# A change to a kernel

A Trainium2 kernel in Tile. Each change is traced through the code before it is run; then its result is given, and at the end why.

## The inputs

From the reference program:

~~~python
kernel_name = 'mk_conv_preact_d4_conv_nchw64_d9e0af'
~~~

The reference program's inputs, by name, type and shape:

~~~text
x: float32 [16, 64, 128, 128]
L0_conv_conv_w: float32 [64, 64]
L2_conv_W: float32 [64, 64, 3, 3]
L2_conv_b: float32 [64]
L3_conv_w_bin: float32 [64, 64, 3, 3]
L3_conv_w1x1: float32 [64, 64, 1, 1]
L3_conv_b1x1: float32 [64]
L3_conv_gamma: float32 [64]
L3_conv_beta: float32 [64]
~~~

## The kernel

This version passes the check below.

~~~python
from contextlib import ExitStack
import numpy as np
import concourse.bass as bass
import concourse.tile as tile
from concourse import mybir
from concourse._compat import with_exitstack
F32 = mybir.dt.float32
AF = mybir.ActivationFunctionType
ALU = mybir.AluOpType
AX = mybir.AxisListType
B, C, H, W = 16, 64, 128, 128
P = 128
HW = H * W
HH = H // 2
NP = H // 2
R = 8
NS = HH // R
EARLY = 3
CP = 4
GN_EPS = 1e-5
BN_EPS = 1e-5
TO_SLOTS = [(0, 0, 1, 0), (0, 1, 0, 0), (0, 1, 1, 1), (1, 0, 0, 1), (1, 0, 1, 2), (1, 1, 0, 2)]
TO_PAIRS = [(0, 0, 0, 1), (0, 0, 1, 0), (0, 1, 0, 0), (1, 0, 1, 2), (1, 1, 0, 2), (1, 1, 1, 1)]
PLANE = NP * W
NAMES = [("I", P), ("same", P), ("hsame", P), ("gavg", P), ("gmean", P), ("g2", P), ("bnavg", P), ("Id", C), ("q", 1),
         ("keep0", 1), ("keep1", 1), ("lower", 1), ("upper", 1)]
AT = {}
K_END = 0
for _n, _w in NAMES:
    AT[_n] = (K_END, K_END + _w)
    K_END += _w
class InOrder:
    def __init__(self, tc, engine):
        self.tc, self.engine = tc, engine
    def __getattr__(self, name):
        call = getattr(self.engine, name)
        def ordered(*args, **kwargs):
            return self.tc.keep_in_program_order(call(*args, **kwargs))
        return ordered
def constants():
    k = np.zeros((P, K_END), np.float32)
    p = np.arange(P)
    ch = p % C
    def put(name, a):
        k[:, AT[name][0]:AT[name][1]] = a
    same = ch[:, None] == ch[None, :]
    pair = ch[:, None] // 2 == ch[None, :] // 2
    put("I", np.eye(P))
    put("same", same)
    put("hsame", 0.5 * same)
    put("gavg", 0.25 * pair)
    put("gmean", pair / (2.0 * HW))
    put("g2", (ch[:, None] // 2 == p[None, :] // 4) / (2.0 * HW))
    put("bnavg", (ch[:, None] == (p // 2)[None, :]) / (B * HW))
    put("Id", ch[:, None] == np.arange(C)[None, :])
    put("q", 0.25)
    c2 = p // 2
    put("keep0", (~((c2 >= C // 4) & (c2 < C // 2)))[:, None])
    put("keep1", (~(c2 < C // 4))[:, None])
    put("lower", (p < C)[:, None])
    put("upper", (p >= C)[:, None])
    return k
@with_exitstack
def tile_kernel(ctx: ExitStack, tc: tile.TileContext, x, cw_h, w2_t, b2, wbin_t, w1_t, b1, gamma, beta, consts, out):
    nc = tc.nc
    pe, dve, act, sp = (InOrder(tc, e) for e in (nc.tensor, nc.vector, nc.scalar, nc.sync))
    PSUM = bass.MemoryType.PSUM
    cpool = ctx.enter_context(tc.tile_pool(name="cpool", bufs=1))
    dram = ctx.enter_context(tc.tile_pool(name="dram", bufs=1, space=bass.MemoryType.DRAM))
    small = ctx.enter_context(tc.tile_pool(name="small", bufs=4))
    kc = cpool.tile([P, K_END], F32, name="kc")
    nc.sync.dma_start(kc, consts)
    def k(name):
        return kc[:, AT[name][0]:AT[name][1]]
    def load_const(src, shape, name):
        t = cpool.tile(shape, F32, name=name)
        nc.sync.dma_start(t, src)
        return t
    cwh = load_const(cw_h, [P, C], "cwh")
    b2_sb = load_const(b2, [P, 1], "b2_sb")
    b1_sb = load_const(b1, [P, 1], "b1_sb")
    gamma_sb = load_const(gamma, [P, 1], "gamma_sb")
    beta_sb = load_const(beta, [P, 1], "beta_sb")
    bn_sum = cpool.tile([P, B * NS], F32, name="bn_sum")
    bn_sq = cpool.tile([P, B * NS], F32, name="bn_sq")
    x2_d = [dram.tile([W + 2 * C * PLANE + W], F32, name=f"x2_d{b}") for b in range(B)]
    x3_d = [dram.tile([C * HW], F32, name=f"x3_d{b}") for b in range(B)]
    y_d = [dram.tile([C * HW], F32, name=f"y_d{b}") for b in range(B)]
    def flat(ap):
        return ap.rearrange("p j w -> p (j w)")
    def halves(d, h, r0, n):
        v = d[0:C * HW].rearrange("(c r) -> c r", r=HW)
        return v[:, (h * HH + r0) * W:(h * HH + r0 + n) * W]
    def pairs(d, s):
        return d.rearrange("(c j s w) -> c j s w", j=NP, s=2, w=W)[:, :, s, :]
    def planes(d, shift=0):
        return d[W + shift:W + shift + 2 * C * PLANE].rearrange("(p j w) -> p j w", j=NP, w=W)
    with ExitStack() as ph:
        wpool = ph.enter_context(tc.tile_pool(name="wpool", bufs=1))
        xin = ph.enter_context(tc.tile_pool(name="xin", bufs=2))
        work = ph.enter_context(tc.tile_pool(name="work", bufs=2))
        ring = ph.enter_context(tc.tile_pool(name="ring", bufs=2))
        stp = ph.enter_context(tc.tile_pool(name="stp", bufs=2))
        ps_two = ph.enter_context(tc.tile_pool(name="ps_two", bufs=2, space=PSUM))
        ps_one = ph.enter_context(tc.tile_pool(name="ps_one", bufs=1, space=PSUM))
        ps_po = ph.enter_context(tc.tile_pool(name="ps_po", bufs=1, space=PSUM))
        ps_g = ph.enter_context(tc.tile_pool(name="ps_g", bufs=1, space=PSUM))
        ps_sm = ph.enter_context(tc.tile_pool(name="ps_sm", bufs=1, space=PSUM))
        def sv(name, n=1):
            return small.tile([P, n], F32, tag=name, name=name)
        bank = ps_sm.tile([P, 512], F32, name="bank")
        turn = [0]
        def sm(n, rows=P):
            if n > 8:
                return bank[0:rows, P:P + n]
            turn[0] = (turn[0] + 1) % 16
            return bank[0:rows, 8 * turn[0]:8 * turn[0] + n]
        xw = wpool.tile([P, W // 2, C + 1, 2], F32, name="xw")
        nc.gpsimd.memset(xw[:, :, C, :], 1.0)
        xh = wpool.tile([P, 3, R + 2, W + 2], F32, name="xh")
        nc.gpsimd.memset(xh, 0.0)
        junk = wpool.tile([P, R * W], mybir.dt.bfloat16, name="junk")
        wbd = wpool.tile([P, P], F32, name="wbd")
        nc.gpsimd.memset(wbd, 0.0)
        w2 = wpool.tile([P, 3, 3, P], F32, name="w2")
        w3 = wpool.tile([P, 3, 3, P], F32, name="w3")
        nc.gpsimd.memset(w2, 0.0)
        nc.gpsimd.memset(w3, 0.0)
        w2_d = dram.tile([C, 2, 2, 3, P], F32, name="w2_d")
        nc.scalar.dma_start(w2_d.rearrange("c s j k o -> (c s) (j k o)"), w2[:, 0:2].rearrange("p j k o -> p (j k o)"))
        for slot, i, o, ky in TO_SLOTS:
            nc.scalar.dma_start(w2_d[:, i, slot, :, o * C:(o + 1) * C], w2_t[:, ky])
        nc.scalar.dma_start(w2[:, 0:2].rearrange("p j k o -> p (j k o)"), w2_d.rearrange("c s j k o -> (c s) (j k o)"))
        wr = wpool.tile([P, 2, 3, P], F32, name="wr")
        nc.gpsimd.memset(wr, 0.0)
        nc.vector.tensor_copy(wr[:, 0, :, C:P], w2[:, 0, :, C:P])
        nc.vector.tensor_copy(wr[:, 1, :, 0:C], w2[:, 1, :, 0:C])
        w0 = wpool.tile([P, P], F32, name="w0")
        nc.gpsimd.memset(w0, 0.0)
        wb = work.tile([P, R + 1, W + 2], F32, tag="u", name="wb")
        wb = flat(wb)[0:C, 0:9 * C].rearrange("p (y x c) -> p y x c", y=3, x=3)
        w1 = work.tile([P, R, W + 2], F32, tag="e", name="w1", bufs=1)[0:C, 0, 0:C]
        nc.scalar.dma_start(wb, wbin_t)
        nc.scalar.dma_start(w1, w1_t)
        for ky in range(3):
            pw = sm(3 * C, rows=C).rearrange("p (k c) -> p k c", k=3)
            for kx in range(3):
                nc.tensor.matmul(pw[:, kx, :], wb[:, ky, kx, :], w1, start=True, stop=True)
            for slot, i, o, kk in TO_PAIRS:
                if kk == ky:
                    nc.vector.tensor_copy(w3[i * C:(i + 1) * C, slot, :, o * C:(o + 1) * C], pw)
        for w in (w2, w3):
            nc.vector.tensor_add(w[:, 2], w[:, 0], w[:, 1])
        chains = []
        def tick():
            for c in list(chains):
                if next(c, chains) is chains:
                    chains.remove(c)
        def rstd(mE, eps):
            me = sv("me", 2)
            dve.tensor_copy(me, mE)
            nv = sv("nv")
            dve.scalar_tensor_tensor(nv, me[:, 0:1], me[:, 0:1], me[:, 1:2], op0=ALU.mult, op1=ALU.subtract)
            var = sv("var")
            dve.tensor_scalar(var, nv, -1.0, eps, op0=ALU.mult, op1=ALU.add)
            yield
            sd = sv("sd")
            act.activation(sd, var, AF.Sqrt)
            yield
            r0 = sv("r0")
            dve.reciprocal(r0, sd)
            e = sv("e")
            dve.scalar_tensor_tensor(e, var, r0, r0, op0=ALU.mult, op1=ALU.mult)
            dve.tensor_scalar(e, e, -0.5, 1.5, op0=ALU.mult, op1=ALU.add)
            r = sv("r")
            dve.tensor_mul(r, r0, e)
            return r, me[:, 0:1]
        def coefficients(st, avg, put):
            s2 = sv("s2", 2)
            dve.tensor_reduce(s2, st, axis=AX.X, op=ALU.add)
            pm = sm(2)
            pe.matmul(pm, k(avg), s2, start=True, stop=True)
            yield
            r, mean = yield from rstd(pm, GN_EPS)
            co = sv("co", 2)
            dve.tensor_copy(co[:, 0:1], r)
            dve.scalar_tensor_tensor(co[:, 1:2], mean, -1.0, r, op0=ALU.mult, op1=ALU.mult)
            put(co)
        lead = {}
        def gram_chain(b, pg):
            gs = stp.tile([P, C + 1], F32, tag="gs", name=f"gs_{b}", bufs=1)
            dve.tensor_copy(gs, pg)
            gd = sm(C + 1)
            pe.matmul(gd, k("same"), gs, start=True, stop=True)
            yield
            g = stp.tile([P, C + 1], F32, tag="g", name=f"g_{b}", bufs=1)
            dve.tensor_scalar_mul(g, gd, 1.0 / HW)
            mu = g[:, C:C + 1]
            st = sv("st0", 2)
            dve.tensor_copy(st[:, 0:1], mu)
            junk0 = stp.tile([P, C], F32, tag="junk0", name=f"junk0_{b}", bufs=1)
            dve.scalar_tensor_tensor(
                junk0, g[:, 0:C], 1.0, k("Id"), op0=ALU.mult, op1=ALU.mult, accum_out=st[:, 1:2]
            )
            pm = sm(2)
            pe.matmul(pm, k("gavg"), st, start=True, stop=True)
            yield
            r, mean = yield from rstd(pm, GN_EPS)
            vv = sv("vv", 5)
            dve.tensor_scalar_mul(vv[:, 0:1], mu, -1.0)
            dve.tensor_sub(vv[:, 1:2], mu, mean)
            dve.tensor_copy(vv[:, 2:3], mu)
            dve.tensor_sub(vv[:, 3:4], mu, mean)
            dve.tensor_scalar_mul(vv[:, 4:5], mean, -1.0)
            pr = sm(2 * P, rows=2)
            pe.matmul(pr[:, 0:P], vv[:, 0:2], k("hsame"), start=True, stop=True)
            pe.matmul(pr[:, P:2 * P], vv[:, 2:4], k("hsame"), start=True, stop=True)
            yield
            rw = stp.tile([2, 2 * P], F32, tag="rw", name=f"rw_{b}", bufs=1)
            dve.tensor_copy(rw, pr)
            yield
            pc = sm(C)
            pe.matmul(pc, rw[:, 0:P], rw[:, P:P + C], start=True, stop=True)
            yield
            cs = stp.tile([P, 2, C], F32, tag="cs", name=f"cs_{b}", bufs=1)
            for s in range(2):
                dve.tensor_add(cs[:, s, :], pc, g[:, 0:C])
            rc = stp.tile([P, C], F32, tag="rc", name=f"rc_{b}", bufs=1)
            dve.tensor_scalar(rc, cwh, r, 0.5, op0=ALU.mult, op1=ALU.mult)
            csf = cs.rearrange("p s c -> p (s c)")
            pq = sm(C)
            pe.matmul(pq, csf, rc, start=True, stop=True)
            yield
            r2 = sv("r2")
            dve.tensor_mul(r2, r, r)
            for s in range(2):
                rows = slice(s * C, (s + 1) * C)
                dve.tensor_scalar_mul(wbd[rows, rows], pq[rows], r2[rows])
            ad = stp.tile([P, C], F32, tag="ad", name=f"ad_{b}", bufs=1)
            dve.scalar_tensor_tensor(ad, pq, r2, k("Id"), op0=ALU.mult, op1=ALU.add)
            abd = stp.tile([P, P], F32, tag="abd", name=f"abd_{b}", bufs=EARLY + 3)
            dve.tensor_add(abd, wbd, k("I"))
            yield
            pd = sm(C + 3)
            pe.matmul(pd[:, 0:C], csf, ad, start=True, stop=True)
            pe.matmul(pd[:, C:C + 2], abd, vv[:, 2:4], start=True, stop=True)
            pe.matmul(pd[:, C + 2:C + 3], wbd, vv[:, 4:5], start=True, stop=True)
            yield
            pp = stp.tile([P, 2, C], F32, tag="pp", name=f"pp_{b}", bufs=1)
            for s in range(2):
                dve.tensor_mul(pp[:, s, :], pd[:, 0:C], ad)
            av = sv("av", 3)
            dve.tensor_copy(av, pd[:, C:C + 3])
            pk = sm(1)
            pe.matmul(pk, pp.rearrange("p s c -> p (s c)"), k("q"), start=True, stop=True)
            yield
            bias = sv("bias")
            dve.tensor_copy(bias, av[:, 2:3])
            st1 = sv("st1", 2)
            dve.tensor_add(st1[:, 0:1], av[:, 0:1], bias)
            t = sv("t1")
            dve.scalar_tensor_tensor(t, av[:, 1:2], av[:, 1:2], pk, op0=ALU.mult, op1=ALU.subtract)
            dve.scalar_tensor_tensor(
                st1[:, 1:2], st1[:, 0:1], st1[:, 0:1], t, op0=ALU.mult, op1=ALU.subtract
            )
            pm = sm(2)
            pe.matmul(pm, k("gavg"), st1, start=True, stop=True)
            yield
            r, mean = yield from rstd(pm, GN_EPS)
            co = stp.tile([P, 4], F32, tag="co1", name=f"co1_{b}", bufs=EARLY + 3)
            dve.tensor_copy(co[:, 0:1], r)
            dve.tensor_sub(co[:, 1:2], bias, mean)
            dve.tensor_mul(co[:, 1:2], co[:, 1:2], r)
            dve.reciprocal(co[:, 2:3], r)
            dve.tensor_copy(co[:, 3:4], mean)
            lead[b] = abd, co
        class Gram:
            first, last = 0, NS + 1
            def __init__(self, b):
                self.b, self.xr, self.w = b, {}, 0
            def at(self, i, q):
                b = self.b
                CG = C // 8
                if i < NS:
                    if i % 2 == 0 and q == 0:
                        for m in range(i + 2 if i else 0, min(i + 4, NS)):
                            t = xin.tile([P, CG, W], F32, tag="xr", name=f"xr_{b}_{m}", bufs=4)
                            sp.dma_start(t, x[b].rearrange("c h w -> h c w")[:, m * CG:(m + 1) * CG, :])
                            self.xr[m] = t
                    if i % 2 == 1 and q == 3:
                        for m in (i - 1, i):
                            act.copy(
                                xw[:, :, m * CG:(m + 1) * CG, :].rearrange("p w c t -> p c w t"),
                                self.xr.pop(m).rearrange("p c (w t) -> p c w t", t=2),
                            )
                    return
                n = 4 * (i - NS) + q
                if n == 0:
                    self.pg = ps_g.tile([P, CP, W], F32, tag="g", name=f"pg_{b}")[:, 0, 0:C + 1]
                for _ in range(22 if n < 4 else 20 if n < 6 else 0):
                    w = self.w
                    s = w % 2
                    pe.matmul(
                        self.pg[s * C:(s + 1) * C, :], xw[:, w // 2, 0:C, s], xw[:, w // 2, :, s],
                        start=(w < 2), stop=(w >= W - 2),
                    )
                    self.w += 1
                if n == 6:
                    chains.append(gram_chain(b, self.pg))
        lo, hi = slice(0, C), slice(C, P)
        coefs2, coefs3 = {}, {}
        class Front:
            first, last = -3, NS
            def __init__(self, b):
                self.b, self.xs, self.po, self.x2 = b, {}, {}, {}
                self.st = stp.tile([P, 2, NS], F32, tag="st2", name=f"st2_{b}")
            def chunk(self, i):
                return xh[:, (self.b * NS + i) % 3]
            def normalized(self, dst, src, rows=slice(0, P)):
                act.activation(dst, src, AF.Identity, bias=self.co[rows, 1:2], scale=self.co[rows, 0:1])
            def load(self, i):
                b = self.b
                t = xin.tile([P, R, W], F32, tag="x", name=f"x_{b}_{i}")
                for h in range(2):
                    sp.dma_start(flat(t[h * C:(h + 1) * C]), halves(x[b].rearrange("c h w -> (c h w)"), h, i * R, R))
                self.xs[i] = t
            def mix(self, i, g):
                po = ps_po.tile([P, CP, W], F32, tag="po", name=f"po_{self.b}_{i}_{g}")
                pe.matmul(po, self.abd, self.xs[i][:, g * CP:(g + 1) * CP, :], start=True, stop=True)
                self.po[i, g] = po
            def prepare(self, i, g):
                po = self.po[i, g]
                self.normalized(self.chunk(i)[:, 1 + g * CP:1 + (g + 1) * CP, 1:1 + W], po)
                if g == 0 and i > 0:
                    self.normalized(self.chunk(i - 1)[:, R + 1, 1:1 + W], po[:, 0, :])
                if g == 1 and i + 1 < NS:
                    self.normalized(self.chunk(i + 1)[:, 0, 1:1 + W], po[:, CP - 1, :])
            def at(self, i, q):
                b = self.b
                if q == 0:
                    if i == -3:
                        self.xe = xin.tile([P, W], F32, tag="xe", name=f"xe_{b}", bufs=1)
                        sp.dma_start(self.xe[lo], x[b][:, HH, :])
                        sp.dma_start(self.xe[hi], x[b][:, HH - 1, :])
                        sp.dma_start(x2_d[b][0:W].rearrange("(p w) -> p w", p=1), w0[0:1, 0:W])
                    if i + 3 < NS:
                        self.load(i + 3)
                    if -1 <= i < NS - 1:
                        self.prepare(i + 1, 1)
                    if 1 <= i:
                        self.store(i - 1)
                        act.activation(
                            junk.rearrange("p (j w) -> p j w", w=W), self.x2.pop(i - 1), AF.Square,
                            accum_out=self.st[:, 1, i - 1:i],
                        )
                    if i == NS:
                        chains.append(coefficients(self.st, "g2", lambda co: coefs2.update({b: co})))
                if q == 1 and -2 <= i < NS - 2:
                    if i == -2:
                        self.abd, self.co = lead.pop(b)
                        self.pe = ps_g.tile([P, CP, W], F32, tag="g", name=f"pe_{b}")[:, 0, :]
                        pe.matmul(self.pe, self.abd, self.xe, start=True, stop=True)
                    self.mix(i + 2, 0)
                if q == 2:
                    if i == -2:
                        nc.gpsimd.memset(self.chunk(0)[lo, 0, :], 0.0)
                        self.normalized(self.chunk(0)[hi, 0, 1:1 + W], self.pe[hi], hi)
                        self.pel = small.tile([P, W], F32, tag="pel", name=f"pel_{b}", bufs=1)
                        self.normalized(self.pel[lo], self.pe[lo], lo)
                    if i == NS - 2:
                        nc.gpsimd.memset(self.chunk(NS - 1)[hi, R + 1, :], 0.0)
                        act.copy(self.chunk(NS - 1)[lo, R + 1, 1:1 + W], self.pel[lo])
                if 0 <= i < NS:
                    self.sobel(i, q)
                if q == 2 and -2 <= i < NS - 2:
                    self.prepare(i + 2, 0)
                if q == 3 and -2 <= i < NS - 2:
                    self.mix(i + 2, 1)
                    self.xs.pop(i + 2)
            def sobel(self, i, q):
                b = self.b
                v = self.chunk(i)
                if q == 0:
                    self.u = work.tile([P, R + 1, W + 2], F32, tag="u", name=f"u_{b}_{i}")
                    self.e = work.tile([P, R, W + 2], F32, tag="e", name=f"e_{b}_{i}", bufs=1)
                    dve.scalar_tensor_tensor(
                        self.u, v[:, 1:R + 2, :], 3.0, v[:, 0:R + 1, :], op0=ALU.mult, op1=ALU.add
                    )
                    dve.tensor_sub(self.e, v[:, 2:R + 2, :], v[:, 0:R, :])
                h, p = self.u[:, 0:R, :], self.e[:, :, 0:W + 1]
                gx, gy = h[:, :, 0:W], p[:, :, 0:W]
                if q == 1:
                    dve.scalar_tensor_tensor(h, h, 3.0, self.u[:, 1:R + 1, :], op0=ALU.mult, op1=ALU.add)
                    dve.scalar_tensor_tensor(p, self.e[:, :, 1:W + 2], 3.0, p, op0=ALU.mult, op1=ALU.add)
                    dve.tensor_sub(gx, h[:, :, 2:W + 2], gx)
                if q == 2:
                    act.activation(gx, gx, AF.Abs)
                    dve.scalar_tensor_tensor(gy, gy, 3.0, p[:, :, 1:W + 1], op0=ALU.mult, op1=ALU.add)
                if q == 3:
                    act.activation(gy, gy, AF.Abs)
                    x2 = gx
                    dve.scalar_tensor_tensor(
                        x2, v[:, 1:1 + R, 1:1 + W], self.co[:, 2:3], gx, op0=ALU.mult, op1=ALU.add
                    )
                    dve.scalar_tensor_tensor(
                        x2, gy, self.co[:, 3:4], x2, op0=ALU.add, op1=ALU.add, accum_out=self.st[:, 0, i:i + 1]
                    )
                    self.x2[i] = x2
            def store(self, i):
                d = planes(x2_d[self.b]).rearrange("(c s) j w -> c s j w", s=2)
                for h in range(2):
                    for s in range(2):
                        j0 = (h * HH + i * R) // 2
                        sp.dma_start(
                            d[:, s, j0:j0 + R // 2, :],
                            self.x2[i][h * C:(h + 1) * C].rearrange("p (j s) w -> p s j w", s=2)[:, s],
                        )
        def by_parity(t):
            v = t[:, 0:R, :].rearrange("p (j s) w -> p s j w", s=2)
            return v[:, 0], v[:, 1]
        def difference(tag, t, b, i, n=R):
            d = ring.tile([P, CP, W], F32, tag=tag, name=f"{tag}_{b}_{i}")
            even, odd = by_parity(t)
            after = t[:, 1:R + 1, :].rearrange("p (j s) w -> p s j w", s=2)[:, 1]
            m = n // 2
            dve.tensor_sub(d[:, 0:m], after[:, 0:m], odd[:, 0:m])
            dve.tensor_sub(even[:, 0:m], even[:, 0:m], odd[:, 0:m])
            return d
        def products(p, wts, srcs):
            n = 0
            for kx in (1, 0, 2):
                o0, o1 = (0, W) if kx == 1 else (1, W) if kx == 0 else (0, W - 1)
                for wt, src in zip(wts, srcs):
                    pe.matmul(
                        p[:, :, o0:o1], wt[:, kx, :], src[:, :, o0 + kx - 1:o1 + kx - 1],
                        start=(n == 0), stop=(n == 3 * len(wts) - 1),
                    )
                    n += 1
        def shared(p, wt, t, m=CP):
            products(p[:, 0:m], [wt[:, 2]], [by_parity(t)[1][:, 0:m]])
        def own(p, n, wt, t, d, m=CP):
            products(p[:, 0:m], [wt[:, n]], [(d if n else by_parity(t)[0])[:, 0:m]])
        tiles3 = {}
        class Layer2:
            first, last = -2, NS
            def __init__(self, b):
                self.b, self.v, self.d, self.res, self.p = b, {}, {}, {}, {}
                self.st = stp.tile([P, 2, NS], F32, tag="st3", name=f"st3_{b}")
                tiles3[b] = []
            def load(self, i):
                b = self.b
                t = ring.tile([P, R + 1, W], F32, tag="v2", name=f"v2_{b}_{i}", bufs=3)
                parts = [(i * R, 0, R + 1)] if i + 1 < NS else [(i * R, 0, R), (0, R, 1)]
                for p0, p1, shift in ((0, P // 4, 1), (P // 4, P // 2, -1), (P // 2, P, 0)):
                    for j, at, n in parts:
                        sp.dma_start(flat(t[p0:p1, at:at + n]), flat(planes(x2_d[b], shift)[p0:p1, j:j + n, :]))
                self.v[i] = t
            def load_residual(self, i):
                b = self.b
                t = ring.tile([P, R, W], F32, tag="xr2", name=f"xr2_{b}_{i}")
                src = planes(x2_d[b]).rearrange("(c s) j w -> c s j w", s=2)
                sp.dma_start(flat(t[hi]), flat(src[:, 1, i * R:(i + 1) * R, :]))
                parts = [(i * R + 1, 0, R)] if i + 1 < NS else [(i * R + 1, 0, R - 1), (0, R - 1, 1)]
                for j, at, n in parts:
                    sp.dma_start(flat(t[lo, at:at + n]), flat(src[:, 0, j:j + n, :]))
                self.res[i] = t
            def store(self, i):
                d, t = x3_d[self.b], tiles3[self.b][i]
                for s in range(2):
                    v = pairs(d, 1)[:, i * R:(i + 1) * R, :].rearrange("c (n s) w -> c s n w", s=2)
                    sp.dma_start(v[:, s], t[hi, s])
                for s in range(2):
                    j = i * R + 1 + s
                    m = CP if i + 1 < NS or s == 0 else CP - 1
                    if j + 2 * m <= NP:
                        v = pairs(d, 0)[:, j:j + 2 * m, :].rearrange("c (n s) w -> c s n w", s=2)[:, 0]
                    else:
                        v = pairs(d, 0)[:, j - 1:j - 1 + 2 * m, :].rearrange("c (n s) w -> c s n w", s=2)[:, 1]
                    sp.dma_start(v, t[lo, s, 0:m])
                if i + 1 == NS:
                    sp.dma_start(pairs(d, 0)[:, 0:1, :], t[lo, 1, CP - 1:CP])
            def at(self, i, q):
                b = self.b
                closing = i + 1 == NS
                m = CP - 1 if closing else CP
                if q == 0:
                    if i + 2 < NS:
                        self.load(i + 2)
                    if 1 <= i:
                        x3 = tiles3[b][i - 1]
                        two = self.p.pop(i - 1)[0]
                        dve.scalar_tensor_tensor(
                            x3.rearrange("p s j w -> p (s j w)"), two.rearrange("p s j w -> p (s j w)"), 1.0,
                            x3.rearrange("p s j w -> p (s j w)"), op0=ALU.mult, op1=ALU.add,
                            accum_out=self.st[:, 0, i - 1:i],
                        )
                if q == 1:
                    if -1 <= i < NS - 1:
                        self.load_residual(i + 1)
                    if 1 <= i:
                        act.activation(
                            junk, tiles3[b][i - 1].rearrange("p s j w -> p (s j w)"), AF.Square,
                            accum_out=self.st[:, 1, i - 1:i],
                        )
                    if i == NS:
                        chains.append(coefficients(self.st, "gmean", lambda co: coefs3.update({b: co})))
                if q == 2:
                    if -1 <= i < NS - 1:
                        if i == -1:
                            self.co = coefs2.pop(b)
                        t = self.v[i + 1]
                        act.activation(t, t, AF.Identity, bias=self.co[:, 1:2], scale=self.co[:, 0:1])
                        act.mul(t[:, :, 0:1], t[:, :, 0:1], k("keep0"))
                        act.mul(t[:, :, W - 1:W], t[:, :, W - 1:W], k("keep1"))
                    if 0 <= i < NS:
                        t = self.v[i]
                        one = ps_one.tile([P, CP, W], F32, tag="one", name=f"one2_{b}_{i}")
                        two = ps_two.tile([P, 2, CP, W], F32, tag="two", name=f"two2_{b}_{i}")
                        self.p[i] = two, one
                        shared(one, w2, t, m)
                        if closing:
                            pe.matmul(one[:, m, :], w0, t[:, R, :], start=True, stop=True)
                        own(two[:, 0], 0, w2, t, None, m)
                        if closing:
                            products(
                                two[:, 0, m:CP], [w2[:, 0], w2[:, 1]], [t[:, R - 2:R - 1, :], t[:, R - 1:R, :]]
                            )
                    if 1 <= i:
                        self.store(i - 1)
                if q == 3:
                    if -1 <= i < NS - 1:
                        self.d[i + 1] = difference("d2", self.v[i + 1], b, i + 1, R if i + 2 < NS else R - 2)
                    if 0 <= i < NS:
                        t = self.v.pop(i)
                        two, one = self.p[i]
                        own(two[:, 1], 1, w2, t, self.d.pop(i), m)
                        if closing:
                            products(
                                two[:, 1, m:CP], [wr[:, 0], wr[:, 1]], [t[:, R - 1:R, :], t[:, R:R + 1, :]]
                            )
                        x3 = ring.tile([P, 2, CP, W], F32, tag="x3", name=f"x3_{b}_{i}", bufs=NS + 2)
                        tiles3[b].append(x3)
                        for s, res in enumerate(by_parity(self.res.pop(i))):
                            dve.scalar_tensor_tensor(x3[:, s], one, b2_sb, res, op0=ALU.add, op1=ALU.add)
        class Layer3:
            first, last = -1, NS
            def __init__(self, b):
                self.b, self.v, self.d, self.p, self.y = b, {}, {}, {}, {}
            def prepare(self, i):
                b, tiles = self.b, tiles3[self.b]
                t = ring.tile([P, R + 1, W], F32, tag="v3", name=f"v3_{b}_{i}")
                self.v[i] = t
                def norm(dst, src, co):
                    act.activation(dst, src, AF.Identity, bias=co[:, 1:2], scale=co[:, 0:1])
                if i == 0:
                    self.co = coefs3.pop(b)
                    self.edge = {}
                    for half in ("lower", "upper"):
                        self.edge[half] = sv(f"edge_{half}", 2)
                        dve.tensor_scalar_mul(self.edge[half], self.co, k(half))
                    norm(t[:, 0, :], tiles[NS - 1][:, 1, CP - 1, :], self.edge["lower"])
                else:
                    norm(t[:, 0, :], tiles[i - 1][:, 1, CP - 1, :], self.co)
                v = t[:, 1:R + 1, :].rearrange("p (n s) w -> p s n w", s=2)
                norm(v[:, 0], tiles[i][:, 0], self.co)
                m = CP if i + 1 < NS else CP - 1
                norm(v[:, 1, 0:m], tiles[i][:, 1, 0:m], self.co)
                if m < CP:
                    norm(t[:, R, :], tiles[i][:, 1, m, :], self.edge["upper"])
            def at(self, i, q):
                b = self.b
                n = b * NS + i
                if q == 0 and 0 <= i < NS:
                    t = self.v[i]
                    one = ps_one.tile([P, CP, W], F32, tag="one", name=f"one3_{b}_{i}")
                    two = ps_two.tile([P, 2, CP, W], F32, tag="two", name=f"two3_{b}_{i}")
                    self.p[i] = two, one
                    shared(one, w3, t)
                    own(two[:, 0], 0, w3, t, None)
                if q == 1:
                    if 0 <= i < NS:
                        two, one = self.p[i]
                        own(two[:, 1], 1, w3, self.v.pop(i), self.d.pop(i))
                        self.c = ring.tile([P, CP * W], F32, tag="c3", name=f"c3_{b}_{i}", bufs=1)
                        act.activation(self.c, flat(one), AF.Identity, bias=b1_sb)
                    if i + 1 < NS:
                        self.prepare(i + 1)
                    if 1 <= i:
                        y = self.y.pop(i - 1)
                        for s in range(2):
                            for z in range(2):
                                v = pairs(y_d[b], s)[:, (i - 1) * R:i * R, :].rearrange("c (n z) w -> c z n w", z=2)
                                sp.dma_start(v[:, z], y[s * C:(s + 1) * C, z])
                if q == 2:
                    if 0 <= i < NS:
                        y = ring.tile([P, 2, CP, W], F32, tag="y", name=f"y_{b}_{i}")
                        self.y[i] = y
                        two = self.p.pop(i)[0].rearrange("p s j w -> p s (j w)")
                        dve.scalar_tensor_tensor(
                            y.rearrange("p s j w -> p s (j w)"), two, 1.0,
                            self.c.unsqueeze(1).to_broadcast([P, 2, CP * W]),
                            op0=ALU.mult, op1=ALU.add, accum_out=bn_sum[:, n:n + 1],
                        )
                    if i + 1 < NS:
                        self.d[i + 1] = difference("d3", self.v[i + 1], b, i + 1)
                if q == 3 and 0 <= i < NS:
                    act.activation(
                        junk, self.y[i].rearrange("p s j w -> p (s j w)"), AF.Square, accum_out=bn_sq[:, n:n + 1]
                    )
        starts = ((Layer3, 36), (Layer2, 26), (Front, 15))
        live = {}
        def run(stage, b, i, q):
            if 0 <= b < B and stage.first <= i <= stage.last:
                if (stage, b) not in live:
                    live[stage, b] = stage(b)
                live[stage, b].at(i, q)
        pace = {}
        at = 0
        for b in range(B):
            half = 1 <= b <= 2 * EARLY
            pace[b] = at, 2 if half else 1
            at += NS // 2 if half else NS
        for step in range(8 * (B - 1) + 36 + NS + 1):
            for q in range(4):
                for stage, at in starts:
                    for b in range(B):
                        run(stage, b, step - at - NS * b, q)
                for b in range(B):
                    at, n = pace[b]
                    for m in range(n):
                        v = 4 * n * (step - at) + n * q + m
                        run(Gram, b, v // 4, v % 4)
                tick()
        while chains:
            tick()
    ps_sm = ctx.enter_context(tc.tile_pool(name="ps_bn", bufs=1, space=PSUM))
    mv = cpool.tile([P, 2], F32, name="mv")
    dve.tensor_reduce(mv[:, 0:1], bn_sum, axis=AX.X, op=ALU.add)
    dve.tensor_reduce(mv[:, 1:2], bn_sq, axis=AX.X, op=ALU.add)
    pm = ps_sm.tile([P, 2], F32, name="pm_bn")
    pe.matmul(pm, k("bnavg"), mv, start=True, stop=True)
    me = cpool.tile([P, 2], F32, name="me_bn")
    dve.tensor_copy(me, pm)
    var = cpool.tile([P, 1], F32, name="var_bn")
    dve.scalar_tensor_tensor(var, me[:, 0:1], me[:, 0:1], me[:, 1:2], op0=ALU.mult, op1=ALU.subtract)
    dve.tensor_scalar(var, var, -1.0, BN_EPS, op0=ALU.mult, op1=ALU.add)
    sd = cpool.tile([P, 1], F32, name="sd_bn")
    act.activation(sd, var, AF.Sqrt)
    r0 = cpool.tile([P, 1], F32, name="r0_bn")
    dve.reciprocal(r0, sd)
    e = cpool.tile([P, 1], F32, name="e_bn")
    dve.scalar_tensor_tensor(e, var, r0, r0, op0=ALU.mult, op1=ALU.mult)
    dve.tensor_scalar(e, e, -0.5, 1.5, op0=ALU.mult, op1=ALU.add)
    sc = cpool.tile([P, 1], F32, name="sc")
    dve.tensor_mul(sc, r0, e)
    dve.tensor_mul(sc, sc, gamma_sb)
    sh = cpool.tile([P, 1], F32, name="sh")
    dve.tensor_mul(sh, me[:, 0:1], sc)
    dve.tensor_sub(sh, beta_sb, sh)
    io = ctx.enter_context(tc.tile_pool(name="io", bufs=6))
    N = 16 * W
    NQ = HH * W // N
    parts = [(b, q) for b in range(B) for q in range(NQ)]
    loaded = {}
    def whole(d, q):
        return d.rearrange("(p n) -> p n", p=P)[:, q * N:(q + 1) * N]
    def fetch(n):
        if n < len(parts):
            b, q = parts[n]
            yt = io.tile([P, N], F32, tag="yt", name=f"yt_{b}_{q}")
            sp.dma_start(yt, whole(y_d[b], q))
            rt = io.tile([P, N], F32, tag="rt", name=f"rt_{b}_{q}")
            sp.dma_start(rt, whole(x3_d[b], q))
            loaded[n] = yt, rt
    for n in range(4):
        fetch(n)
    for n, (b, q) in enumerate(parts):
        fetch(n + 4)
        yt, rt = loaded.pop(n)
        act.activation(yt, yt, AF.Relu, bias=sh, scale=sc)
        dve.scalar_tensor_tensor(rt, yt, 255.0, rt, op0=ALU.min, op1=ALU.add)
        sp.dma_start(whole(out[b].rearrange("c h w -> (c h w)"), q), rt)
def kernel(x, L0_conv_conv_w, L2_conv_W, L2_conv_b, L3_conv_w_bin, L3_conv_w1x1, L3_conv_b1x1, L3_conv_gamma,
           L3_conv_beta):
    import concourse.bacc as bacc
    from concourse.bass_utils import run_bass_kernel_spmd
    def laid(a):
        return np.ascontiguousarray(a)
    def both(a):
        return laid(np.tile(np.asarray(a).reshape(C, -1), (2, 1)))
    def twice(a):
        return laid(np.repeat(np.asarray(a).reshape(C, -1), 2, axis=0))
    given = {
        "x": laid(x),
        "cw_h": both(np.asarray(L0_conv_conv_w).T),
        "w2_t": laid(np.asarray(L2_conv_W).transpose(1, 2, 3, 0)),
        "b2": both(L2_conv_b),
        "wbin_t": laid(np.asarray(L3_conv_w_bin).transpose(0, 2, 3, 1)),
        "w1_t": laid(np.asarray(L3_conv_w1x1).reshape(C, C).T),
        "b1": both(L3_conv_b1x1),
        "gamma": twice(L3_conv_gamma),
        "beta": twice(L3_conv_beta),
        "consts": constants(),
    }
    nc = bacc.Bacc("TRN2", target_bir_lowering=False, num_devices=1)
    args = {
        n: nc.dram_tensor(f"in_{n}", a.shape, mybir.dt.from_np(a.dtype), kind="ExternalInput").ap()
        for n, a in given.items()
    }
    out = nc.dram_tensor("out_0", (B, C, H, W), F32, kind="ExternalOutput").ap()
    with tile.TileContext(nc) as tc:
        tile_kernel(tc, **args, out=out)
    res = run_bass_kernel_spmd(nc, [{f"in_{n}": a for n, a in given.items()}], core_ids=[0])
    return res.results[0]["out_0"]
~~~

## The check

Each version is built for the chip and then run in the instruction-level simulator with its race detector on. The run must end, and the outputs must be finite and agree with the reference within bounds. A version can fail by a data race, a semaphore race, a deadlock, NaN or inf, wrong values, a read of memory that it has not written, or a refusal by the build. The simulator fills memory that was never written with NaN and refuses most reads of bytes that still belong to an earlier tile. Tile gives a tile its slot at its first write; tiles of one tag take their slots in the order in which the code first writes them, while other ready work may be reordered; a deadlock over slots is found when the kernel is built.

## Change 1, to the kernel above

~~~diff
--- before.py
+++ after.py
@@ -619,7 +619,7 @@
         for b in range(B):
             half = 1 <= b <= 2 * EARLY
             pace[b] = at, 2 if half else 1
-            at += NS // 2 if half else NS
+            at += NS // 2 if half else NS if b else NS + 2
         for step in range(8 * (B - 1) + 36 + NS + 1):
             for q in range(4):
                 for stage, at in starts:
~~~

### Trace

1. The diff has one hunk, the advance of `at` in the `pace` loop. `b = 0` now adds `NS + 2` instead of `NS`. This moves the issue time of `Gram(b)` for `b >= 1`, and with it tags `xr`, `g` (PSUM `ps_g`), `abd`, `co1`, `gs`, the small tags, the tile `xw` and the shared `bank`. No shape or pool size changes.

2. Schedule by hand, with `NS = HH // R = 8`. The expression parses as 4 for `half`, else 8 for `b > 0`, else 10. Before: b0 at 0, b1..b6 at 8, 12, ..., 28, b7 at 32, b15 at 96. After: b0 at 0, b1..b6 at 10, 14, 18, 22, 26, 30, b7 at 34, b8 at 42, b15 at 98. `Gram(15)` ends at step 107 and the loop runs 165 steps, so no Gram is cut off.

3. Is `xw` overwritten while still being read? `Gram(0)` issues matmuls at n = 0..5: 88 at step 8 and 40 at step 9 (q 0, 1). Formerly `Gram(1)` reached v = 7 (i = 1, q = 3) at step 8 q 3 and copied channels 0..15 of image 1 into `xw` before those last 40 matmuls. That mixed a small part of a statistic; the stated pass of the old code shows it stayed inside the bounds. Now that copy comes at v = 7 from step 10, so step 10 q 3, after all 128 matmuls. For the half-pace ones, matmuls end at v = 37 while the successor is at v = 5, below 7. `Gram(6)` reads `xw` at step 34 and `Gram(7)` copies at step 35 q 3. The change removes an overlap and adds none.

4. Is `lead[b]` present when `self.abd, self.co = lead.pop(b)` runs at step 13 + 8b, q 1? `gram_chain` has 14 yields (two `rstd` calls give 2 each), so it sets `lead` on its 15th tick. b0: appended at step 9 q 2, set at the end of step 13 q 0, popped at 13 q 1; tight but unchanged. b1: v = 38 is step 14 q 3, set at 18 q 1, popped at 21 q 1. b6: set 38 q 1, popped 61. b7: appended 43 q 2, set 47 q 0, popped 69. b15: set 111 q 0, popped 133. All present.

5. `ps_g` has one slot shared by `pg` and `pe`; does a `pe` write fall inside a live `pg`? `pg` lives from n = 0 to `dve.tensor_copy(gs, pg)` in the tick of n = 6. b0: steps 8, 9. b1..b6: steps 14, 18, 22, 26, 30, 34. b7 on: 42, 43, then every 8 steps. `pe` lives in q 1..2 of steps 13, 21, 29, 37, 45, ... Residues mod 8 are 5 for `pe` and 2, 3, 6 for the later `pg`; steps 8, 9 lie before 13. No interleaving, hence no slot cycle.

6. `abd` and `co1` have `EARLY + 3` = 6 slots. b6 writes `abd` near step 36, while b0 last reads it at step 20 (`mix`) and `co` at step 22. b7 writes near 46; b1 is done by 30. b15 writes near 109; b9 is done by 94. A later Gram only eases this.

7. Do the one-slot tags (`gs`, `g`, `junk0`, `rw`, `cs`, `rc`, `ad`, `pp`) and `wbd` see two chains at once? In ticks, b0 runs 38..52, b1 59..73, b2 75..89, b6 139..153, b7 174..188, then every 32. They are disjoint, so the wide `sm(n > 8)` region is also used by one chain at a time.

8. Small tags have 4 slots, and the chains now line up differently. Front's `coefficients` start at tick 92 + 32b, Layer2's at 137 + 32b, each 4 ticks. Gram 3 (91..105) overlaps Front 0 (92..95): two `me` and two `r` allocations while Gram holds one, below four. From b7 the last Gram tick (188) meets a Front chain's first tick, which allocates only `s2`. Narrow `bank` slots rotate over 16 and are read on the next tick; every matmul there is a single start/stop group, so clearing the bank's bits, as the Trainium skill's PSUM page describes, loses no partial sum.

9. `xr` has 4 slots: i = 0 loads m = 0..3, i = 2 loads 4, 5 after the copies of 0, 1 at i = 1 q 3, and i = 7 q 3 empties the last before the successor's i = 0. b1 begins at step 10, after b0's last copy at step 7. Loads and copies are kept in program order, and that order is satisfiable.

10. Nothing found fails. The riskiest spot is the shared `g` slot under the shifted phase, closed by `pe` falling on steps equal to 5 mod 8, away from every `pg`. The values should move towards the reference, if at all. The forecast is a pass.

Verdict before the run: it passes the check (chance of passing: 95 in 100).

### Result

The version passed the check. It also gave the right result on a Trainium2 chip.

## Why change 1 passed

A near version deadlocked:

~~~text
DeadlockException: Deadlock detected!
Tile pe_0_532 (needed by I-533, InstMatmult from kernel.py::38) is waiting for a slot of tag 'g' of pool 'ps_g' (bufs=1); all of that tag's slots are held by pg_1_466.
Tile x_0_2_632 (needed by I-633, InstDMACopy from kernel.py::38) is waiting for a slot of tag 'x' of pool 'xin' (bufs=2); all of that tag's slots are held by x_0_0_436, x_0_1_463.
If the tiles on a line above must be live at the same time, raise bufs= for their tag or give some of them another tag.
  line 711, in kernel: with tile.TileContext(nc) as tc:
~~~

From that version to this one:

~~~diff
--- before.py
+++ after.py
@@ -620,5 +620,5 @@
             half = 1 <= b <= 2 * EARLY
             pace[b] = at, 2 if half else 1
-            at += NS // 2 if half else NS if b else NS + 1
+            at += NS // 2 if half else NS if b else NS + 2
         for step in range(8 * (B - 1) + 36 + NS + 1):
             for q in range(4):
~~~

`ps_g` has `bufs=1`, and tag `g` serves both `pg` (Gram) and `pe` (Front). `pe` and `mix` instructions are kept in program order, so the slot must be free, in code order, before `pe_0` is first written. `Front(0)` writes it at step 13, q 1.

In the near version `Gram(1)` starts at step 9 with pace 2, so n = 0 falls at step 13, q 0, and `dve.tensor_copy(gs, pg)` runs in the tick at q 3. `pg_1` therefore holds the slot while `pe_0` waits, and `pg_1`'s remaining matmuls stand behind `pe_0`'s in the kept order: a cycle. The message names `pe_0_532` and `pg_1_466`. The line on `x_0_2_632` is likely a knock-on: the `mix` readers of the first two `x` tiles stand behind the same matmul.

`NS + 2` starts `Gram(1)` at step 10, so `pg_1` lives in step 14, after `pe_0` is read at step 13, q 2. Later, `pe` falls on steps 5 mod 8, and `pg` on 6 or 2 (b1..b6), then 2 and 3 from b7. The deciding rule, slot reuse against kept order, comes from the code and the message.

The trace in hindsight. The forecast was right. Step 5 decided it: it placed every `pg` window and every `pe` window and found them disjoint; recounted, they are. Step 4's tight case also holds: `lead` for b0 is set in the tick of step 13, q 0, one quarter before its pop. The passes in simulator and on chip settle the doubts on the `small` tags and `xr` for this version. Step 10's guess that the values move towards the reference is not shown by any run, though step 3's overlap in the old schedule, a copy before the last 40 matmuls of `Gram(0)`, is real in the code.

To carry over. When a software schedule is shifted by a step, lay out in quarter steps the lifetimes of every one-slot tag shared by two stages, and check that none of one stage's first writes falls inside the other's window while an engine's instructions are kept in program order.
